# A change to a kernel

A Trainium2 kernel in raw Bass. Each change is traced through the code before it is run; then its result is given, and at the end why.

## The inputs

From the reference program:

~~~python
kernel_name = 'mk_adj_resnorm_d2_adj_r2_60d248'
~~~

The reference program's inputs, by name, type and shape:

~~~text
x: float32 [32, 256, 128]
adj: float32 [32, 256, 256]
L0_gnn_w_se: float32 [3, 128]
L0_gnn_b_se: float32 [3]
L0_gnn_conv1_w: float32 [128, 128, 1]
L0_gnn_bn1_g: float32 [128]
L0_gnn_bn1_b: float32 [128]
L0_gnn_bn1_m: float32 [128]
L0_gnn_bn1_v: float32 [128]
L0_gnn_conv2_w: float32 [128, 128, 17]
L0_gnn_bn2_g: float32 [128]
L0_gnn_bn2_b: float32 [128]
L0_gnn_bn2_m: float32 [128]
L0_gnn_bn2_v: float32 [128]
L0_gnn_w_msg: float32 [128, 128]
L0_gnn_b_msg: float32 [128]
L0_gnn_w_ih: float32 [384, 256]
L0_gnn_b_ih: float32 [384]
L0_gnn_w_hh: float32 [384, 128]
L0_gnn_b_hh: float32 [384]
L1_gnn_eps: float32 [1]
L1_gnn_W1: float32 [128, 256]
L1_gnn_b1: float32 [256]
L1_gnn_W2: float32 [256, 128]
L1_gnn_b2: float32 [128]
~~~

## The kernel

This version passes the check below. Parts that the changes do not touch are left out, as marked.

~~~python
import concourse.bass as bass
from concourse import mybir
from contextlib import ExitStack
import numpy as np
B, N, D = 32, 256, 128
TAPS = 17
HID = 256
NSE = 3
EPS = 1e-5
GB = 4
GROUPS = B // GB
P = 128
PAR = N // P
T = N // PAR
PAIRS = GB // 2
COLS = GB * N
PC = COLS // PAIRS
BLK = PC // P
TQ = T // 2
PAD = (TAPS // 2) // (2 * PAR)
TL = TQ + 2 * PAD
QC = GB * TQ
NM = (TAPS + 1) // 2
NTAP = (5, 5, 4, 5, 5, 4, 4, 4, 4)
SLOT = {("conv1", 0): 0}
# ... lines 26 to 28 left out
NSLOT = len(SLOT)
S_GATE = SLOT[("hid", 0)]
# ... lines 31 to 56 left out
def gnn_kernel(nc, t, out):
# ... lines 58 to 63 left out
    out_v = out.rearrange("(g h b) (t r) d -> g h t b (r d)", h=PAIRS, b=GB // PAIRS, r=PAR)
    ctx = ExitStack()
    with ctx:
        def sb(name, shape, dt=fp32):
            return ctx.enter_context(nc.sbuf_tensor(name, shape, dt))
        def sem(name):
            return ctx.enter_context(nc.semaphore(name))
# ... lines 71 to 80 left out
        w1raw = later_w[:, W1_AT:W1_AT + HID]
# ... lines 82 to 91 left out
        wh = sb("wh", [P, NSLOT, P], f32r)
        wl = sb("wl", [P, NSLOT, P], f32r)
        w1h = sb("w1h", [P, HID], f32r)
        w1l = sb("w1l", [P, HID], f32r)
# ... lines 96 to 98 left out
        fact = sb("fact", [P, PAR * GB, 2, NFACT])
        halfsq = sb("halfsq", [P, PAR * GB, NSE])
        facthl = sb("facthl", [P, 2, PAR * GB, QW], f32r)
        factT = sb("factT", [P, 2, N], f32r)
        msg = sb("msg", [P, PAR, GB, D])
        adjT = [sb(f"adjT{i}", [P, GB, PAR, N]) for i in range(2)]
        amat = sb("amat", [P, GB, PAR, N])
        nmph = sb("nmph", [P, COLS], f32r)
        nmpl = sb("nmpl", [P, COLS], f32r)
        h1 = sb("h1", [P, GB, PAR, 2, TL])
        dv = sb("dv", [P, 2, GB, 2, TL])
        sth = sb("sth", [P, 3, 3, GB, TL], f32r)
        stl = sb("stl", [P, 3, 3, GB, TL], f32r)
# ... lines 112 to 116 left out
        dx = sb("dx", [P, 2, GB, TL])
        usum = sb("usum", [P, GB, PAR, T])
        pre = usum
        xch = sb("xch", [P, GB, PAR, T], f32r)
        xcl = sb("xcl", [P, GB, PAR, T], f32r)
# ... lines 122 to 124 left out
        xw = sb("xw", [P, PAIRS, PC])
# ... lines 126 to 128 left out
        xn = sb("xn", [P, PAIRS, BLK, D])
# ... lines 130 to 133 left out
        ot = tail[:, HID // P * COLS:].rearrange("p (h k d) -> p h k d", h=PAIRS, k=BLK)
        c2raw = tail[:, 0:TAPS * P].rearrange("p (k o) -> p k o", k=TAPS)
        gslots = gbuf[:, :, :, :].rearrange("p a h n -> p (a h n)").rearrange("p (k o) -> p k o", o=P)
        graw, msum = gslots[:, 0:9, :], gslots[:, 9:9 + NM, :]
        qsum = adjT[1][:, :, :, :].rearrange("p b r n -> p (b r n)").rearrange("p (k o) -> p k o", o=P)
# ... lines 139 to 150 stand in the diff
        STORED = [stage(f"out{h}_stored", 16) for h in range(PAIRS)]
        XH_READY = stage("xh_ready", 2)
        XL_READY = stage("xl_ready", 2)
        C1_FULL = stage("conv1_full", 2)
# ... lines 155 to 162 stand in the diff
        BMS_READY = stage("conv_bm_ready", 1)
        ES_READY = stage("conv_m_sum_ready", 1)
        U_READY = stage("usum_ready", 2)
        G_READY = stage("conv_ab_sum_ready", 2)
        PRE_READY = stage("pre_ready", 2)
# ... lines 168 to 170 left out
        S_READY = stage("se_ready", 3)
# ... lines 172 to 202 left out
        STATS = [stage(f"stats{k}_ready", 2) for k in (1, 2)]
        VE = [stage(f"var_eps{k}_ready", 2) for k in (1, 2)]
        RSTD = [stage(f"rstd{k}_ready", 2) for k in (1, 2)]
# ... lines 206 to 216 left out
        consts_loaded = sem("consts_loaded")
        first_loaded = sem("first_loaded")
        x_pair0_loaded = sem("x_pair0_loaded")
        conv2_loaded = sem("conv2_loaded")
        gates_loaded = sem("gates_loaded")
        later_loaded = sem("later_loaded")
        exponent_set = sem("exponent_set")
        pads_zeroed = sem("pads_zeroed")
        factors_set = sem("factors_set")
        bn_var_ready = sem("bn_var_ready")
        bn_rsqrt_ready = sem("bn_rsqrt_ready")
        bn_ready = sem("bn_ready")
        prep_chain = sem("prep_chain")
        tap_pairs = sem("tap_pairs")
# ... lines 231 to 245 stand in the diff
        def msg_bank(k):
            q0, q1 = MSG_BANKS[k]
            b = fb[k] if k < 2 else cb[2]
            return b[:, 0:(q1 - q0) * MSGW].rearrange("p (q c) -> p q c", c=MSGW)
        msg_blocks = msg[:, :, :, :].rearrange("p r b d -> p (r b) d")
        def flat(ap):
            return ap.rearrange("p b r n -> p (b r n)")
        def full(ap):
            return ap.bitcast(fp32)
# ... lines 255 to 276 left out
        def bank(kind, h, c, k=0):
            if c is None:
                n = {"gate": 4 * h + k, "y": Y_TILE + h, "agg": AGG_TILE + h, "hid": HID_TILE + 2 * h + k,
                     "out": OUT_TILE + h}[kind]
                return bb[n % 3][:, part(c)]
            return LAST_BANKS[LAST_TILES.index((kind, item(h, c), k)) % 8][:, part(c)]
        CONV_AT = ((0, 0), (1, 0), (1, 1), (0, 1), (2, 0), (2, 1), (0, 0), (1, 0), (1, 1))
        def conv_half(n):
            b, half = CONV_AT[n]
            return cb[b][:, half * QC:(half + 1) * QC]
# ... lines 287 to 292 left out
        def by_graph(ap):
            return ap.rearrange("p q (b m) -> p b q m", b=GB)
        def stream_odd(st):
            return (h1[:, :, 1, 1, :], dv[:, 0, :, 1, :], dv[:, 1, :, 1, :])[st]
        def stream_even(st):
            return (h1[:, :, 1, 0, :], dv[:, 0, :, 0, :], dv[:, 1, :, 0, :])[st]
        def one_on(ap):
            return bass.AP(ap.tensor, ap.offset + 1, ap.ap)
# ... lines 301 to 311 left out
        def _(sp):
            def load_x(g, u):
                done(sp.dma_start(xv[u][:, :], x_v[g, :, :]), X_LOADED)
            def load_adj(g, u):
                done(sp.dma_start(flat(adjT[u][:, :, :, :]), adj_v[g, :, :]), ADJ_LOADED)
            def store(g, h, c=None):
                wait(sp, OT_READY, g, item(h, c) + 1)
                q = slice(part_blocks(c).start, part_blocks(c).stop)
                dst = out_v[g, h, :, c:c + 1, :] if halved(c) else out_v[g, h, :, :, :]
                done(sp.dma_start(dst, ot[:, h, q, :].rearrange("p (b r) d -> p b (r d)", r=PAR)), STORED[h])
            def prologue():
                sp.dma_start(first_w[:, :], t["first"]).then_inc(first_loaded, 16)
                sp.dma_start(xv[0][:, cols(0)], x_v[0, :, cols(0)]).then_inc(x_pair0_loaded, 16)
                done(sp.dma_start(xv[0][:, cols(1)], x_v[0, :, cols(1)]), X_LOADED)
                sp.dma_start(c2raw[:, 0:5, :], t["conv2"][:, 0:5, :]).then_inc(conv2_loaded, 16)
                sp.dma_start(c2raw[:, 5:9, :], t["conv2"][:, 5:9, :]).then_inc(conv2_loaded, 16)
                sp.dma_start(later_w[:, :], t["later"]).then_inc(later_loaded, 16)
                sp.wait_ge(conv2_loaded, 64)
                wait(sp, X_LOADED, 0, 16)
                load_x(1, 1)
# ... lines 332 to 338 stand in the diff
                if front:
                    wait(sp, XWX_READY, gb, 2)
                    load_x(s + 1, 1 - u)
                    wait(sp, AGG_FULL, gb, 2)
                    wait(sp, A_READY, s, 1)
# ... lines 344 to 346 left out
            def last(g, u):
                for h, c in LAST_ITEMS:
                    store(g, h, c)
                wait(sp, STORED[0], g, 16)
                wait(sp, STORED[1], g, 32)
            run(sp, prologue, steady, last)
        @block.gpsimd
        def _(pool):
            def split_diff(g, st):
                ev, od = stream_even(st), stream_odd(st)
                if st == 0:
                    wait(pool, H1_READY, g, 2)
                else:
                    wait(pool, DV_READY, g, (1, 3)[st - 1])
                if st == 0:
                    wait(pool, ST_READY[2], g - 1, 2)
                else:
# ... lines 364 to 369 stand in the diff
                done(pool.tensor_tensor(dv[:, 0, :, :, :], h1[:, :, 0, :, :], h1[:, :, 1, :, :], ALU.subtract), DV_READY)
            def diff_b(g):
                wait(pool, ST_READY[2], g - 1, 1)
                done(pool.tensor_tensor(dv[:, 1, :, 0, :], h1[:, :, 0, 1, :], h1[:, :, 1, 0, :], ALU.subtract), DV_READY)
                done(pool.tensor_tensor(dv[:, 1, :, 1, :], one_on(h1[:, :, 0, 0, :]), h1[:, :, 1, 1, :],
                                        ALU.subtract), DV_READY)
# ... lines 376 to 379 left out
            def residual(g, u, h, c=None):
                wait(pool, XW_READY, g, item(h, c) + 1)
                done(pool.tensor_tensor(xw[:, h, part(c)], xw[:, h, part(c)], xv[u][:, part_cols(h, c)], ALU.mult),
                     XWX_READY)
            def add_b2(g, h, c=None):
# ... lines 385 to 387 left out
                done(pool.tensor_tensor(ot[:, h, q, :], xn[:, h, q, :],
                                        b2bc.unsqueeze(1).to_broadcast([P, len(part_blocks(c)), D]), ALU.add), XNB_READY)
            def mask(g, u, b):
                wait(pool, E_READY, g, b + 1)
                wait(pool, ADJ_LOADED, g, 16)
                done(pool.tensor_tensor(amat[:, b, :, :], amat[:, b, :, :], adjT[u][:, b, :, :], ALU.mult),
                     A_READY)
# ... lines 395 to 399 left out
            def prologue():
# ... lines 401 to 403 left out
                pool.memset(h1[:, :, :, :, :], 0.0).then_inc(pads_zeroed, 1)
                pool.memset(full(facthl[:, :, :, :]), 0.0).then_inc(factors_set, 1)
                pool.memset(fact[:, :, :, :], 1.0).then_inc(factors_set, 1)
                pool.wait_ge(exponent_set, 1)
# ... lines 408 to 435 stand in the diff
                    add_diagonal(0, 0, b)
            def steady(s, u, front):
                gb, gm = s - 1, s
                residual(gb, 1 - u, 0)
                split_diff(gm, 2)
# ... lines 441 to 445 left out
                for b in range(GB):
                    mask(gm, u, b)
                rsqrt(1, gb, 0)
                rsqrt(1, gb, 1)
                if front:
                    split_diff(s + 1, 0)
                    diff_a(s + 1)
                    split_diff(s + 1, 1)
                    diff_b(s + 1)
                for b in range(GB):
# ... lines 456 to 469 left out
        def _(act):
            def high(dst, src, name):
                done(act.activation(dst, src, ACT.Copy), name)
            def x_high(g, u):
                wait(act, X_LOADED, g, 16)
                for h in range(PAIRS):
                    high(xh[u][:, cols(h)], xv[u][:, cols(h)], XH_READY)
            def h1_out(g, h, ahead=False):
                if h == 0:
                    wait(act, DV_READY, g - 1, 3)
                    wait(act, DX_READY[0], g - 1, 2)
                    wait(act, ST_READY[0], g - 1, 1)
                wait(act, C1_FULL, g, h + 1)
                done(act.activation(h1[:, 2 * h:2 * h + 2, :, :, PAD:PAD + TQ].rearrange("p b r q m -> p (b r) q m"),
                                    conv1_bank(h, ahead)[:, :].rearrange("p (c m q) -> p c q m", c=GB, q=2), ACT.Relu,
                                    bias=bn[:, 2:3], scale=bn[:, 0:1]), H1_READY)
            def odd_high(g, st):
                if st == 0:
                    wait(act, H1_READY, g, 2)
                else:
                    wait(act, DV_READY, g, (1, 3)[st - 1])
                wait(act, CONV_FULL[3 * st + 2], g - 1, 1)
                high(sth[:, st, 0, :, :], stream_odd(st), STH_READY[st])
            def diff_high(g, st):
                wait(act, DX_READY[st], g, 2)
                high(sth[:, st, 1:3, :, :].rearrange("p k b t -> p (k b t)"),
                     dx[:, :, :, :].rearrange("p k b t -> p (k b t)"), STH_READY[st])
            def mm_out(g):
                wait(act, CONV_FULL[0], g, 1)
                wait(act, G_READY, g - 1, 2)
                done(act.activation(mms[:, :], conv_half(0), ACT.Identity, bias=bn[:, 5:6], scale=bn[:, 3:4]), MMS_READY)
            def am_out(g):
                wait(act, CONV_FULL[3], g, 1)
                wait(act, G_READY, g - 1, 1)
                done(act.activation(ams[:, :], conv_half(3), ACT.Copy, scale=bn[:, 3:4]), AMS_READY)
            def bm_out(g):
                wait(act, CONV_FULL[6], g, 1)
                wait(act, ES_READY, g, 1)
                done(act.activation(bms[:, :], conv_half(6), ACT.Copy, scale=bn[:, 3:4]), BMS_READY)
            def factors_out(g):
                wait(act, FT_FULL, g, 1)
                done(act.activation(factT[:, :, :].rearrange("p s n -> p (s n)"), fb[0][:, :], ACT.Copy), FT_READY)
            def exps(g, b):
                wait(act, DIST_FULL, g, b + 1)
                done(act.activation(amat[:, b, :, :].rearrange("p r n -> p (r n)"), fb[b % 2][:, :], ACT.Exp,
                                    scale=2.0), E_READY)
# ... lines 516 to 522 left out
            def gates(g, h, c=None):
                wait(act, HN_FULL, g, item(h, c) + 1)
                done(act.activation(ghn[:, h, part(c)], bank("gate", h, c, 1), ACT.Identity,
                                    bias=gbias[:, 2:3], scale=0.5), GHN_READY)
                wait(act, R_FULL, g, item(h, c) + 1)
                done(act.activation(tr[:, h, part(c)], bank("gate", h, c, 0), ACT.Tanh,
                                    bias=gbias[:, 0:1], scale=0.5), TR_READY)
                wait(act, Z_FULL, g, item(h, c) + 1)
                done(act.activation(tz[:, h, part(c)], bank("gate", h, c, 2), ACT.Tanh,
                                    bias=gbias[:, 1:2], scale=0.5), TZ_READY)
                wait(act, TZ_READY, g, item(h, c) + 1)
                done(act.activation(xw[:, h, part(c)], tz[:, h, part(c)], ACT.Identity, bias=three[:, 0:1]), XW_READY)
# ... lines 535 to 537 left out
            def xconv_high(g, par):
                wait(act, PRE_READY, g, par + 1)
                done(act.activation(xch[:, :, par, :], pre[:, :, par, :], ACT.Relu), XCH_READY)
            def h_high(g, h, c=None):
                wait(act, AGG_FULL, g, item(h, c) + 1)
                high(hh[:, h, part(c)], bank("agg", h, c), HH_READY)
# ... lines 544 to 549 left out
            def hidden(g, h, c=None):
                for f in range(2):
                    wait(act, W1_FULL, g, 2 * item(h, c) + f + 1)
                    done(act.activation(hid[:, h, f, part(c)], bank("hid", h, c, f), ACT.Relu,
                                        bias=vec[:, B1 + f:B1 + f + 1]), HID_READY)
            def tap_high(n):
                k = SLOT[(n, 0)]
                act.activation(wh[:, k:k + NTAP[n], :], traw[n], ACT.Copy).then_inc(w_high, 1)
            def prologue():
# ... lines 559 to 562 left out
                act.activation(wh[:, 0, :], c1raw, ACT.Copy).then_inc(w_high, 1)
                act.wait_ge(x_pair0_loaded, 16)
                high(xh[0][:, cols(0)], xv[0][:, cols(0)], XH_READY)
                wait(act, X_LOADED, 0, 16)
                high(xh[0][:, cols(1)], xv[0][:, cols(1)], XH_READY)
                act.wait_ge(pads_zeroed, 1)
# ... lines 569 to 614 stand in the diff
                for k in range(3):
                    msg_out(gm, k)
                odd_high(gm, 1)
                gates(gb, 0)
                diff_high(gm, 1)
                factors_out(gm)
                gates(gb, 1)
                odd_high(gm, 2)
                diff_high(gm, 2)
                am_out(gm)
                if front:
                    x_high(gf, 1 - u)
                bm_out(gm)
                exps(gm, 0)
                exps(gm, 1)
                xconv_high(gm, 0)
                h_high(gb, 0)
                h_high(gb, 1)
                exps(gm, 2)
                exps(gm, 3)
# ... lines 635 to 639 left out
                if front:
                    h1_out(gf, 1)
                    odd_high(gf, 0)
                    nmp_high(gm, 1)
                    diff_high(gf, 0)
                    xconv_high(gm, 1)
                else:
                    xconv_high(gm, 1)
# ... lines 648 to 651 left out
            def last(g, u):
                gates(g, 0, WHOLE)
                out_norm(g - 1, 0)
                gates(g, 1, 0)
                out_norm(g - 1, 1)
                gates(g, 1, 1)
# ... lines 658 to 665 left out
        def _(dve):
            def low(dst, src, hi, name):
                done(dve.tensor_tensor(dst, src, full(hi), ALU.subtract), name)
# ... lines 669 to 671 left out
            def odd_low(g, st):
                wait(dve, STH_READY[st], g, 1)
                low(stl[:, st, 0, :, :], stream_odd(st), sth[:, st, 0, :, :], ST_READY[st])
            def diff_low(g, st):
                wait(dve, STH_READY[st], g, 2)
                low(stl[:, st, 1:3, :, :].rearrange("p k b t -> p (k b t)"), dx[:, :, :, :].rearrange("p k b t -> p (k b t)"),
                    sth[:, st, 1:3, :, :].rearrange("p k b t -> p (k b t)"), ST_READY[st])
            def messages(g, k):
                q0, q1 = MSG_BANKS[k]
                m = msg_bank(k)
                wait(dve, MSG_FULL, g, k + 1)
                wait(dve, NMP_FULL, g - 1, 2)
                done(dve.tensor_tensor(msg_blocks[:, q0:q1, :], m[:, :, 0:D],
                                       bmsg.unsqueeze(1).to_broadcast([P, q1 - q0, D]), ALU.add), MSUM_READY)
                done(dve.tensor_tensor(fact[:, q0:q1, :, 1:1 + NSE],
                                       m[:, :, D:D + NSE].unsqueeze(2).to_broadcast([P, q1 - q0, 2, NSE]),
                                       bse.unsqueeze(1).unsqueeze(1).to_broadcast([P, q1 - q0, 2, NSE]), ALU.add), S_READY)
            def sides(at, step):
                a = facthl[:, 0, :, at:at + NFACT]
                return bass.AP(a.tensor, a.offset, [a.ap[0], a.ap[1], [PAR * GB * QW + step, 2], [1, NFACT]])
            def factors(g):
                wait(dve, S_READY, g, 3)
                s = fact[:, :, 0, 1:1 + NSE]
                done(dve.scalar_tensor_tensor(halfsq[:, :, :], s, -0.5, s, ALU.mult, ALU.mult), SSQ_READY)
                u = bass.AP(fact[:, :, :, :].tensor, fact[:, 0, 0, 1 + NSE:2 + NSE].offset,
                            [fact[:, :, :, :].ap[0], [2 * NFACT, PAR * GB], [1, 2]])
                wait(dve, SSQ_READY, g, 1)
                done(dve.tensor_reduce(u, halfsq[:, :, :].unsqueeze(2).to_broadcast([P, PAR * GB, 2, NSE]),
                                       mybir.AxisListType.X, ALU.add), U_SE_READY)
                wait(dve, U_SE_READY, g, 1)
                wait(dve, FT_FULL, g - 1, 1)
                done(dve.tensor_copy(sides(0, 0), fact[:, :, :, :]), FHI_READY)
                wait(dve, FHI_READY, g, 1)
                done(dve.tensor_tensor(sides(NFACT, NFACT), fact[:, :, :, :], full(sides(0, 0)), ALU.subtract),
                     FLO_READY)
                done(dve.tensor_copy(sides(2 * NFACT, -NFACT), full(sides(0, 0))), FACT_READY)
            def nmp_low(g, h):
                wait(dve, NH_READY, g, h + 1)
                low(nmpl[:, cols(h)], fb[h][:, :], nmph[:, cols(h)], NL_READY)
            def m_sum(g):
                wait(dve, CONV_FULL[2], g, 1)
                wait(dve, MMS_READY, g, 1)
                wait(dve, PRE_READY, g - 1, 2)
                done(dve.scalar_tensor_tensor(esum[:, :, :], conv_pair(1), bn[:, 3:4],
                                              mms[:, :].unsqueeze(1).to_broadcast([P, 2, QC]), ALU.mult, ALU.add), ES_READY)
            def x_sum(g, u, par):
                wait(dve, ES_READY, g, 1)
# ... lines 719 to 721 left out
            def g_sum(g, par):
                if par == 0:
                    wait(dve, CONV_FULL[5], g, 1)
                    wait(dve, AMS_READY, g, 1)
                else:
                    wait(dve, CONV_FULL[8], g, 1)
                    wait(dve, BMS_READY, g, 1)
# ... lines 729 to 737 left out
            def xconv_low(g, par):
                wait(dve, XCH_READY, g, par + 1)
                done(dve.scalar_tensor_tensor(xcl[:, :, par, :], pre[:, :, par, :], 0.0, full(xch[:, :, par, :]),
                                              ALU.max, ALU.subtract), XCL_READY)
            def gates(g, u, h, c=None):
# ... lines 743 to 748 left out
                done(dve.tensor_tensor(ghn[:, h, part(c)], bank("gate", h, c, 3), ghn[:, h, part(c)], ALU.add), T2_READY)
            def gates_end(g, h, c=None):
# ... lines 751 to 754 left out
                done(dve.tensor_tensor(tr[:, h, part(c)], tr[:, h, part(c)], xw[:, h, part(c)], ALU.add), Y2_READY)
            def norm_stats(k, g, h, c, src):
                q0, q1 = part_blocks(c).start, part_blocks(c).stop
                for q in range(q0, q1, 2):
                    last = dve.bn_stats(stats[:, k, h, q:q + 2, :].rearrange("p q s -> p (q s)"),
                                        src(q, q + 2).rearrange("p (q d) -> p d q", q=2))
# ... lines 761 to 764 left out
            def y_block(h, c):
                tile, q0 = bank("y", h, c), part_blocks(c).start
# ... lines 767 to 772 left out
            def y_apply(g, h, c=None):
                src = y_block(h, c)
                wait(dve, RSTD[0], g, item(h, c) + 1)
                for q in part_blocks(c):
                    last = dve.tensor_scalar(xn[:, h, q, :], src(q, q + 1), stats[:, 0, h, q, 1:2], rstd[:, 0, h, q:q + 1],
                                             ALU.subtract, ALU.mult)
                done(last, XN_READY)
            def h_low(g, h, c=None):
                wait(dve, HH_READY, g, item(h, c) + 1)
                low(hl[:, h, part(c)], bank("agg", h, c), hh[:, h, part(c)], HL_READY)
            def out_stats(g, h, c=None):
# ... lines 784 to 786 left out
                done(dve.tensor_tensor(row, bank("out", h, c), row, ALU.add), V_READY)
# ... lines 788 to 794 left out
            def prologue():
                n = [0]
                def link(ins):
                    n[0] += 1
                    ins.then_inc(prep_chain, 1)
                    dve.wait_ge(prep_chain, n[0])
                def w_low_part(dst, src, hi, k):
                    dve.wait_ge(w_high, k)
# ... lines 803 to 809 stand in the diff
                w_low_part(wl[:, 0, :], c1raw, wh[:, 0, :], 1)
                dve.wait_ge(bn_rsqrt_ready, 1)
                for k in range(2):
                    c = 3 * k
                    link(dve.tensor_tensor(bn[:, c:c + 1], rs[:, k:k + 1], vec[:, 4 * k:4 * k + 1], ALU.mult))
                    link(dve.tensor_tensor(bn[:, c + 1:c + 2], bn[:, c:c + 1], vec[:, 4 * k + 2:4 * k + 3], ALU.mult))
                    ins = dve.tensor_tensor(bn[:, c + 2:c + 3], vec[:, 4 * k + 1:4 * k + 2], bn[:, c + 1:c + 2], ALU.subtract)
                ins.then_inc(bn_ready, 1)
# ... lines 818 to 824 left out
                dve.tensor_tensor(msum[:, 0:NM - 1, :], c2raw[:, 0:TAPS - 1:2, :], c2raw[:, 1:TAPS:2, :],
                                  ALU.add).then_inc(tap_pairs, 1)
                dve.tensor_copy(msum[:, NM - 1, :], c2raw[:, TAPS - 1, :])
                dve.tensor_copy(qsum[:, 4:10:5, :], c2raw[:, TAPS - 1:TAPS, :].to_broadcast([P, 2, P]))
                dve.wait_ge(tap_pairs, 1)
# ... lines 830 to 872 stand in the diff
                    messages(gm, k)
                factors(gm)
                odd_low(gm, 1)
                gates(gb, 1 - u, 0)
                diff_low(gm, 1)
                gates_end(gb, 0)
                m_sum(gm)
                gates(gb, 1 - u, 1)
                y_stats(gb, 0)
                odd_low(gm, 2)
# ... lines 883 to 885 left out
                diff_low(gm, 2)
# ... lines 887 to 893 left out
                xconv_low(gm, 0)
# ... lines 895 to 899 left out
                nmp_low(gm, 0)
                if front:
                    odd_low(gf, 0)
                    nmp_low(gm, 1)
                    g_sum(gm, 1)
                    diff_low(gf, 0)
# ... lines 906 to 908 left out
                    xconv_low(gm, 1)
                else:
                    g_sum(gm, 1)
                    pre_sum(gm, 1)
                    xconv_low(gm, 1)
                    nmp_low(gm, 1)
                    out_shift(gb, 0)
                    out_shift(gb, 1)
            def last(g, u):
                gates(g, u, 0, WHOLE)
                gates_end(g, 0, WHOLE)
                gates(g, u, 1, 0)
                y_stats(g, 0, WHOLE)
                gates_end(g, 1, 0)
                gates(g, u, 1, 1)
# ... lines 924 to 938 left out
        def _(pe):
            def products(bank, terms, first=True, last=True):
                todo = [(a, b) for (ah, al, bh, bl) in terms for (a, b) in ((ah, bh), (ah, bl), (al, bh))]
                for k, (a, b) in enumerate(todo):
                    ins = pe.matmul(bank, a, b, start=first and k == 0, stop=last and k == len(todo) - 1)
                return ins
            def weights(name, k):
                i = SLOT[(name, k)]
                return wh[:, i, :], wl[:, i, :]
            def taps(g, n, k0=0, k1=None):
                st, kind = n // 3, n % 3
                k1 = NTAP[n] if k1 is None else k1
                if k0 == 0:
                    wait(pe, ST_READY[st], g, 1 if kind == 0 else 2)
                    if n == 0:
                        wait(pe, H1_READY, g, 2)
                    elif n == 1:
                        wait(pe, G_READY, g - 1, 2)
                    elif n == 3:
                        wait(pe, MMS_READY, g, 1)
                    elif n == 4:
                        wait(pe, S_READY, g, 3)
                    elif n == 6:
                        wait(pe, AMS_READY, g, 1)
                    elif n == 7:
                        wait(pe, ES_READY, g, 1)
                bank = conv_half(n).rearrange("p (b t) -> p b t", t=TQ)
                for k in range(k0, k1):
                    ins = products(bank, [weights(n, k) + (sth[:, st, kind, :, k:k + TQ], stl[:, st, kind, :, k:k + TQ])],
# ... lines 968 to 973 stand in the diff
                wait(pe, XL_READY, g, h + 1)
                done(products(conv1_bank(h, ahead)[:, :], [weights("conv1", 0) + (xh[u][:, cols(h)], xl[u][:, cols(h)])]), C1_FULL)
            def messages(g, u):
                wait(pe, XL_READY, g, 2)
                for k, (q0, q1) in enumerate(MSG_BANKS):
                    if k < 2:
                        wait(pe, NL_READY, g - 1, k + 1)
                    else:
                        wait(pe, H1_READY, g, 1)
                    m = msg_bank(k)
                    for q in range(q0, q1):
                        c = (q % GB * PAR + q // GB) * P
                        ins = pe.matmul(m[:, q - q0, :], xv[u][:, c:c + P], wmsg_se, start=True, stop=True)
                    done(ins, MSG_FULL)
            def factors(g):
                wait(pe, FACT_READY, g, 1)
                for s in range(2):
                    for r in range(PAR):
                        a = facthl[:, s, r * GB:(r + 1) * GB, :].rearrange("p b c -> p (b c)")
                        o = (s * PAR + r) * P
                        ins = pe.transpose(fb[0][:, o:o + P], full(a), ident)
                done(ins, FT_FULL)
            def distances(g, b):
# ... lines 997 to 1001 left out
                for rm in range(PAR):
                    ins = pe.matmul(fb[b % 2][:, rm * N:(rm + 1) * N], factT[k, 0, rm * P:(rm + 1) * P],
                                    factT[k, 1, :], start=True, stop=True)
                done(ins, DIST_FULL)
            def gather(tile, c, lhs, rhs):
                for k, b in enumerate((c,) if halved(c) else range(2)):
                    for rm in range(PAR):
                        ins = pe.matmul(tile[:, k * N:(k + 1) * N], lhs(b, rm), rhs(b, rm), start=rm == 0,
                                        stop=rm == PAR - 1)
                return ins
# ... lines 1012 to 1017 left out
            def gates(g, u, h, c=None):
# ... lines 1019 to 1023 left out
                r, hn, z, inn = (bank("gate", h, c, k) for k in range(4))
# ... lines 1025 to 1027 left out
                elif i == 2 or c is None:
# ... lines 1029 to 1033 left out
                elif i == 2 or c is None:
# ... lines 1035 to 1038 left out
                done(products(r, [weights("conv", 0) + xc], first=False), R_FULL)
# ... lines 1040 to 1044 left out
                elif i == 2:
                    wait(pe, TR_READY, g, 2)
                done(products(inn, [weights("nmp", 2) + nm, weights("conv", 2) + xc]), IN_FULL)
            def y_transpose(g, h, c=None):
# ... lines 1049 to 1054 left out
                for k, q in enumerate(part_blocks(c)):
                    ins = pe.transpose(bank("y", h, c)[:, k * P:(k + 1) * P], tr[:, h, q * P:(q + 1) * P], ident)
                done(ins, Y_FULL)
            def aggregate(g, u, h, c=None):
# ... lines 1059 to 1061 left out
                elif h == 0:
# ... lines 1063 to 1065 left out
                done(gather(bank("agg", h, c), c, lambda b, rm: xn[:, h, PAR * b + rm, :],
                            lambda b, rm: adjT[u][:, 2 * h + b, rm, :]), AGG_FULL)
            def mlp1(g, h, c=None):
                i = item(h, c)
                for f in range(2):
# ... lines 1071 to 1076 left out
                    done(products(bank("hid", h, c, f),
                                  [(w1h[:, f * P:(f + 1) * P], w1l[:, f * P:(f + 1) * P],
                                    hh[:, h, part(c)], hl[:, h, part(c)])]), W1_FULL)
            def mlp2(g, h, c=None):
# ... lines 1081 to 1084 left out
                for k, q in enumerate(part_blocks(c)):
                    for f in range(2):
                        ins = pe.matmul(bank("out", h, c)[:, k * P:(k + 1) * P], hid[:, h, f, q * P:(q + 1) * P],
                                        w2[:, f, :], start=f == 0,
                                        stop=f == 1)
                done(ins, W2_FULL)
            def prologue():
                pe.wait_ge(w_low, 1)
                conv1(0, 0, 0)
# ... lines 1094 to 1138 stand in the diff
                taps(gm, 5)
                taps(gm, 6)
                distances(gm, 0)
                distances(gm, 1)
                aggregate(gb, ub, 0)
                taps(gm, 7, 0, 2)
# ... lines 1145 to 1148 left out
                taps(gm, 7, 2, 3)
                mlp1(gb, 1)
                mlp2(gb, 0)
                taps(gm, 7, 3)
                mlp2(gb, 1)
                if front:
                    conv1(gf, ub, 0)
                nmp(gm, 0)
                if front:
                    conv1(gf, ub, 1)
                    taps(gm, 8, 0, 1)
                    nmp(gm, 1)
                    taps(gm, 8, 1)
                else:
                    taps(gm, 8)
                    nmp(gm, 1)
            def last(g, u):
                gates(g, u, 0, WHOLE)
                gates(g, u, 1, 0)
                y_transpose(g, 0, WHOLE)
                gates(g, u, 1, 1)
# ... lines 1170 to 1184 left out
def kernel(**inputs):
# ... lines 1186 to 1191 left out
    for name, a in laid_out({n: inputs[n] for n in _INS}).items():
        arrays[f"in_{name}_dram"] = a
        aps[name] = nc.dram_tensor(f"in_{name}_dram", a.shape, _mybir.dt.from_np(a.dtype), kind="ExternalInput").ap()
    out = nc.dram_tensor("out_0_dram", (B, N, D), _mybir.dt.float32, kind="ExternalOutput").ap()
# ... lines 1196 to 1198 left out
~~~

## The check

Each version is built for the chip and then run in the instruction-level simulator with its race detector on. The run must end, and the outputs must be finite and agree with the reference within bounds. A version can fail by a data race, a semaphore race, a deadlock, NaN or inf, wrong values, a read of memory that it has not written, or a refusal by the build. The simulator fills memory that was never written with NaN and refuses most reads of bytes that still belong to an earlier tile. The race detector takes semaphore waits and drains, with what follows from them, as order. Queue order serves between TensorE's matmuls and transposes, except in the row-tile case below; on another engine it does not order a compute instruction's write after an earlier compute instruction's read, whatever the distance. It also counts as data races, when nothing orders them, two engines on one PSUM bank and 32-partition quadrant, reads included; two matmuls from different row tiles of one tiling mode into one bank and quadrant; and two Pool instructions in which different Q7 cores both read or both write the same 16 partitions, the cores being counted from each operand's start partition. A wait on an engine's compute instruction covers its earlier compute instructions. Most reads of SBUF or PSUM bytes last written under another tensor's name are refused, padding included.

## Change 1, to the kernel above

~~~diff
--- before.py
+++ after.py
@@ -139,12 +139,18 @@
         traw = (qsum[:, 0:5, :], msum[:, 0:NM:2, :], msum[:, 1:NM:2, :],
                 qsum[:, 5:10, :], c2raw[:, 0:TAPS:4, :], c2raw[:, 2:TAPS:4, :],
                 qsum[:, 10:14, :], c2raw[:, 1:TAPS:4, :], c2raw[:, 3:TAPS:4, :])
+        dx0 = [dx] + [t.rearrange("p (k b t) -> p k b t", k=2, b=GB) for t in
+                      (xn[:, :, :, :].rearrange("p h q d -> p (h q d)")[:, 0:2 * GB * TL],
+                       xw[:, :, :].rearrange("p h n -> p (h n)")[:, 0:2 * GB * TL])]
+        W_ORDER = ("conv1", 0, 1, 2, "gates", "w1", 3, 6, 4, 5, 7, 8)
+        def w_count(name):
+            return W_ORDER.index(name) + 1
         fb = [ctx.enter_context(nc.psum_tensor(f"front{i}", [P, PC], fp32)) for i in range(2)]
         bb = [ctx.enter_context(nc.psum_tensor(f"back{i}", [P, PC], fp32)) for i in range(3)]
         cb = [ctx.enter_context(nc.psum_tensor(f"conv{i}", [P, PC], fp32)) for i in range(3)]
         count = {}
-        def stage(name, per_group):
-            count[name] = (sem(name), per_group)
+        def stage(name, per_group, first=0):
+            count[name] = (sem(name), per_group, first)
             return name
         X_LOADED = stage("x_loaded", 16)
         ADJ_LOADED = stage("adj_loaded", 16)
@@ -155,8 +161,8 @@
         H1_READY = stage("h1_ready", 2)
         DV_READY = stage("h1_diff_ready", 3)
         DX_READY = [stage(f"diff{n}_split_ready", 2) for n in "MAB"]
-        STH_READY = [stage(f"stream{n}_high_ready", 2) for n in "MAB"]
-        ST_READY = [stage(f"stream{n}_ready", 2) for n in "MAB"]
+        STH_READY = [stage(f"stream{n}_high_ready", 2, 1) for n in "MAB"]
+        ST_READY = [stage(f"stream{n}_ready", 2, 1) for n in "MAB"]
         CONV_FULL = [stage(f"sub{n}_full", 1) for n in range(9)]
         MMS_READY = stage("conv_mm_ready", 1)
         AMS_READY = stage("conv_am_ready", 1)
@@ -231,15 +237,14 @@
         tap_sums = sem("tap_sums")
         w_high = sem("w_high")
         w_low = sem("w_low")
-        w_gate_low = sem("w_gate_low")
         tap_sums_ab = sem("tap_sums_ab")
         def wait(eng, name, g, j):
-            s, per = count[name]
-            v = g * per + j
+            s, per, first = count[name]
+            v = (g - first) * per + j
             if not (isinstance(v, int) and v <= 0):
                 eng.wait_ge(s, v)
         def done(ins, name):
-            s, per = count[name]
+            s, per, _ = count[name]
             ins.then_inc(s, 16 if per == 16 else 1)
         def blocks(ap):
             return ap.rearrange("p (k c) -> p k c", c=P)
@@ -332,7 +337,8 @@
                 load_adj(0, 0)
                 sp.dma_start(graw, t["gates"]).then_inc(gates_loaded, 16)
                 wait(sp, A_READY, 0, 1)
-                sp.wait_ge(w_low, 10)
+                wait(sp, CONV_FULL[6], 0, 1)
+                sp.wait_ge(w_low, w_count(6))
                 load_adj(1, 1)
             def steady(s, u, front):
                 gb = s - 1
@@ -364,6 +370,14 @@
                     wait(pool, ST_READY[st - 1], g, 2)
                 done(pool.tensor_tensor(dx[:, 0, :, :], ev, od, ALU.subtract), DX_READY[st])
                 done(pool.tensor_tensor(dx[:, 1, :, :], one_on(ev), od, ALU.subtract), DX_READY[st])
+            def first_diff(st):
+                ev, od = stream_even(st), stream_odd(st)
+                if st == 0:
+                    wait(pool, H1_READY, 0, 2)
+                else:
+                    wait(pool, DV_READY, 0, (1, 3)[st - 1])
+                done(pool.tensor_tensor(dx0[st][:, 0, :, :], ev, od, ALU.subtract), DX_READY[st])
+                done(pool.tensor_tensor(dx0[st][:, 1, :, :], one_on(ev), od, ALU.subtract), DX_READY[st])
             def diff_a(g):
                 wait(pool, H1_READY, g, 2)
                 wait(pool, ST_READY[1], g - 1, 1)
@@ -408,28 +422,24 @@
                 pool.wait_ge(bn_var_ready, 1)
                 pool.tensor_tensor(rs[:, :], rs[:, :], minus_half[:, 0:2], ALU.pow).then_inc(bn_rsqrt_ready, 1)
                 pool.wait_ge(pads_zeroed, 1)
-                split_diff(0, 0)
                 pool.wait_ge(conv2_loaded, 64)
                 pool.tensor_tensor(qsum[:, 5:9, :], c2raw[:, 0:TAPS - 1:4, :], c2raw[:, 2:TAPS:4, :],
                                    ALU.add).then_inc(tap_sums_ab, 1)
+                first_diff(0)
                 diff_a(0)
-                split_diff(0, 1)
+                first_diff(1)
+                diff_b(0)
                 pool.tensor_tensor(qsum[:, 10:14, :], c2raw[:, 1:TAPS:4, :], c2raw[:, 3:TAPS:4, :],
                                    ALU.add).then_inc(tap_sums_ab, 1)
-                diff_b(0)
-                mask(0, 0, 0)
-                mask(0, 0, 1)
-                split_diff(0, 2)
-                mask(0, 0, 2)
-                mask(0, 0, 3)
+                first_diff(2)
+                for b in range(GB):
+                    mask(0, 0, b)
+                wait(pool, CONV_FULL[2], 0, 1)
                 split_diff(1, 0)
-                pool.wait_ge(w_high, 11)
-                pool.tensor_tensor(wl[:, S_GATE:S_GATE + 9, :], graw, full(wh[:, S_GATE:S_GATE + 9, :]),
-                                   ALU.subtract).then_inc(w_gate_low, 1)
-                pool.wait_ge(w_high, 12)
-                pool.tensor_tensor(w1l[:, :], w1raw, full(w1h[:, :]), ALU.subtract).then_inc(w_gate_low, 1)
+                wait(pool, CONV_FULL[4], 0, 1)
                 diff_a(1)
                 split_diff(1, 1)
+                wait(pool, CONV_FULL[7], 0, 1)
                 diff_b(1)
                 pool.wait_ge(bn_ready, 3)
                 for b in range(GB):
@@ -569,46 +579,38 @@
                 act.wait_ge(bn_ready, 1)
                 h1_out(0, 0)
                 h1_out(0, 1)
-                odd_high(0, 0)
                 act.wait_ge(tap_sums, 1)
                 tap_high(0)
-                tap_high(1)
-                diff_high(0, 0)
-                tap_high(2)
-                act.wait_ge(tap_sums_ab, 1)
-                tap_high(3)
-                odd_high(0, 1)
-                factors_out(0)
-                tap_high(4)
-                tap_high(5)
-                mm_out(0)
-                exps(0, 0)
-                exps(0, 1)
-                diff_high(0, 1)
-                x_high(1, 1)
-                exps(0, 2)
-                exps(0, 3)
-                act.wait_ge(tap_sums_ab, 2)
-                tap_high(6)
-                tap_high(7)
-                tap_high(8)
-                odd_high(0, 2)
-                am_out(0)
                 for k in range(3):
                     msg_out(0, k)
-                diff_high(0, 2)
+                tap_high(1)
+                mm_out(0)
+                x_high(1, 1)
+                factors_out(0)
+                tap_high(2)
+                for b in range(GB):
+                    exps(0, b)
                 act.wait_ge(gates_loaded, 16)
                 act.activation(wh[:, S_GATE:S_GATE + 9, :], graw, ACT.Copy).then_inc(w_high, 1)
+                act.activation(w1h[:, :], w1raw, ACT.Copy).then_inc(w_high, 1)
+                am_out(0)
+                act.wait_ge(tap_sums_ab, 2)
+                tap_high(3)
+                tap_high(6)
+                wait(act, CONV_FULL[0], 0, 1)
                 h1_out(1, 0, True)
                 h1_out(1, 1, True)
                 odd_high(1, 0)
+                xconv_high(0, 0)
                 bm_out(0)
-                act.activation(w1h[:, :], w1raw, ACT.Copy).then_inc(w_high, 1)
-                xconv_high(0, 0)
                 diff_high(1, 0)
                 nmp_high(0, 0)
                 nmp_high(0, 1)
                 xconv_high(0, 1)
+                tap_high(4)
+                tap_high(5)
+                tap_high(7)
+                tap_high(8)
             def steady(s, u, front):
                 gb, gm, gf = s - 1, s, s + 1
                 mm_out(gm)
@@ -803,7 +805,7 @@
                     dve.tensor_tensor(dst, src, full(hi), ALU.subtract).then_inc(w_low, 1)
                 def tap_low(n):
                     k = SLOT[(n, 0)]
-                    w_low_part(wl[:, k:k + NTAP[n], :], traw[n], wh[:, k:k + NTAP[n], :], 2 + n)
+                    w_low_part(wl[:, k:k + NTAP[n], :], traw[n], wh[:, k:k + NTAP[n], :], w_count(n))
                 dve.wait_ge(first_loaded, 16)
                 dve.tensor_scalar(rs[:, 0:1], vec[:, BN1_V:BN1_V + 1], EPS, None, ALU.add)
                 dve.tensor_scalar(rs[:, 1:2], vec[:, BN2_V:BN2_V + 1], EPS, None, ALU.add).then_inc(bn_var_ready, 1)
@@ -830,43 +832,38 @@
                 dve.tensor_tensor(qsum[:, 0:4, :], msum[:, 0:NM - 1:2, :], msum[:, 1:NM:2, :], ALU.add).then_inc(tap_sums, 1)
                 dve.wait_ge(later_loaded, 16)
                 dve.wait_ge(factors_set, 2)
-                messages(0, 0)
+                for k in range(3):
+                    messages(0, k)
+                factors(0)
                 tap_low(0)
-                odd_low(0, 0)
-                messages(0, 1)
-                messages(0, 2)
-                factors(0)
-                tap_low(1)
-                diff_low(0, 0)
-                tap_low(2)
-                tap_low(3)
-                odd_low(0, 1)
-                tap_low(4)
-                tap_low(5)
-                m_sum(0)
-                diff_low(0, 1)
                 x_low(1, 1, 0)
                 x_low(1, 1, 1)
-                tap_low(6)
-                odd_low(0, 2)
-                tap_low(7)
-                tap_low(8)
-                diff_low(0, 2)
+                tap_low(1)
+                tap_low(2)
+                m_sum(0)
+                w_low_part(wl[:, S_GATE:S_GATE + 9, :], graw, wh[:, S_GATE:S_GATE + 9, :], w_count("gates"))
+                w_low_part(w1l[:, :], w1raw, w1h[:, :], w_count("w1"))
                 x_sum(0, 0, 0)
                 x_sum(0, 0, 1)
                 g_sum(0, 0)
                 pre_sum(0, 0)
+                tap_low(3)
+                tap_low(6)
                 odd_low(1, 0)
+                xconv_low(0, 0)
                 diff_low(1, 0)
                 nmp_low(0, 0)
-                xconv_low(0, 0)
                 dve.wait_ge(consts_loaded, 16)
                 dve.scalar_tensor_tensor(diag[:, :], ident, vec[:, EPS1:EPS1 + 1], ident,
                                          ALU.mult, ALU.add).then_inc(bn_ready, 1)
-                nmp_low(0, 1)
                 g_sum(0, 1)
                 pre_sum(0, 1)
+                nmp_low(0, 1)
                 xconv_low(0, 1)
+                tap_low(4)
+                tap_low(5)
+                tap_low(7)
+                tap_low(8)
             def steady(s, u, front):
                 gb, gm, gf = s - 1, s, s + 1
                 for k in range(3):
@@ -968,6 +965,31 @@
                                    first=k == 0, last=k == NTAP[n] - 1)
                 if k1 == NTAP[n]:
                     done(ins, CONV_FULL[n])
+            def first_taps(n):
+                st, kind = n // 3, n % 3
+                if kind != 0:
+                    wait(pe, DX_READY[st], 0, 2)
+                elif st == 0:
+                    wait(pe, H1_READY, 0, 2)
+                else:
+                    wait(pe, DV_READY, 0, (1, 3)[st - 1])
+                if n == 0:
+                    pe.wait_ge(tap_sums, 1)
+                elif n == 3:
+                    pe.wait_ge(tap_sums_ab, 1)
+                    wait(pe, MMS_READY, 0, 1)
+                elif n == 4:
+                    wait(pe, S_READY, 0, 3)
+                elif n == 6:
+                    pe.wait_ge(tap_sums_ab, 2)
+                    wait(pe, AMS_READY, 0, 1)
+                elif n == 7:
+                    wait(pe, ES_READY, 0, 1)
+                src = stream_odd(st) if kind == 0 else dx0[st][:, kind - 1, :, :]
+                bank = conv_half(n).rearrange("p (b t) -> p b t", t=TQ)
+                for k in range(NTAP[n]):
+                    ins = pe.matmul(bank, traw[n][:, k, :], src[:, :, k:k + TQ], start=k == 0, stop=k == NTAP[n] - 1)
+                done(ins, CONV_FULL[n])
             def conv1(g, u, h, ahead=False):
                 if not ahead:
                     wait(pe, G_READY, g - 1, 1) if h == 0 else wait(pe, BMS_READY, g - 1, 1)
@@ -1094,45 +1116,42 @@
                 conv1(0, 0, 1)
                 pe.wait_ge(later_loaded, 16)
                 messages(0, 0)
-                pe.wait_ge(w_low, 2)
-                taps(0, 0)
+                first_taps(0)
+                first_taps(1)
                 pe.wait_ge(consts_loaded, 16)
                 factors(0)
-                pe.wait_ge(w_low, 3)
-                taps(0, 1)
+                first_taps(2)
                 distances(0, 0)
                 distances(0, 1)
-                pe.wait_ge(w_low, 4)
-                taps(0, 2)
+                first_taps(3)
                 distances(0, 2)
                 distances(0, 3)
-                pe.wait_ge(w_low, 5)
-                taps(0, 3)
-                pe.wait_ge(w_low, 6)
-                taps(0, 4)
-                pe.wait_ge(w_low, 7)
-                taps(0, 5)
+                first_taps(4)
+                first_taps(5)
                 conv1(1, 1, 0, True)
                 conv1(1, 1, 1, True)
-                pe.wait_ge(w_low, 8)
-                taps(0, 6)
-                pe.wait_ge(w_low, 9)
-                taps(0, 7)
+                first_taps(6)
+                first_taps(7)
                 nmp(0, 0)
-                pe.wait_ge(w_low, 10)
-                taps(0, 8)
+                first_taps(8)
                 nmp(0, 1)
-                pe.wait_ge(w_gate_low, 2)
             def steady(s, u, front):
                 gb, gm, gf, ub = s - 1, s, s + 1, 1 - u
+                first = isinstance(s, int) and s == 1
+                if first:
+                    pe.wait_ge(w_low, w_count(2))
                 taps(gm, 0)
                 taps(gm, 1)
                 taps(gm, 2)
                 messages(gm, u)
+                if first:
+                    pe.wait_ge(w_low, w_count("w1"))
                 gates(gb, ub, 0)
                 factors(gm)
                 gates(gb, ub, 1)
                 y_transpose(gb, 0)
+                if first:
+                    pe.wait_ge(w_low, w_count(8))
                 taps(gm, 3)
                 taps(gm, 4)
                 y_transpose(gb, 1)
~~~

### Trace

1. Hunks in order.
   - `dx0`: three homes for the group-0 differences, in `dx`, `xn` and `xw`. `W_ORDER`/`w_count` number the weight splits.
   - `stage` gains `first`. `STH_READY` and `ST_READY` count from group 1.
   - `w_gate_low` goes.
   - SP gates `load_adj(1,1)` on `CONV_FULL[6]` and `w_count(6)`.
   - Pool: `first_diff`, a reordered prologue, waits on `CONV_FULL[2]`, `[4]`, `[7]`. The gate and w1 low parts leave Pool.
   - Act: the group-0 `odd_high`/`diff_high` go, and the tap splits are reordered.
   - DVE: `tap_low` uses `w_count`, the group-0 lows go, and the gate and w1 lows arrive.
   - PE: `first_taps` multiplies raw fp32 taps by raw streams. `steady` waits on `w_low` when s is 1.

2. Sizes and names. T=128, TQ=64, PAD=8//4=2, TL=68, so `2*GB*TL`=544 elements. `xn` flat is 2*4*128=1024 and `xw` flat is 2*512=1024, so both slices fit. The views keep the names `xn` and `xw`, and Pool writes all 544 elements in two halves before PE reads them under the same name. Uninitialised bytes are not reached: PE reads `src[:, :, k:k+TQ]` with k at most 4, and 4+64=68.

3. Operands of `first_taps`. `traw[n][:, k, :]` is [128,128] and the stream slice is [128,4,64], 256 columns. The destination is half a 512-column bank. Both operands come from arrays printed without `f32r` where their declarations show, and `messages` already issues the same unsplit kind of matmul. Each half starts with `start=k == 0`. That clears the whole bank's bits, but the halves of a bank are accumulated one after another, so a finished half loses only bits, not data.

4. Are the raw taps written before PE reads them? Tap 0 uses `qsum[0:5]`. `tap_sums` is raised by the DVE add after the copies of `qsum[4:10:5]` and `msum[NM-1]`, and one wait covers DVE's earlier instructions. Taps 1 and 2 are in `msum`, behind the same wait. Tap 3 waits `tap_sums_ab` 1, tap 6 waits 2. Taps 4, 5, 7 and 8 read `c2raw`, and Pool passed `conv2_loaded` 64 before raising `tap_sums_ab` 1. Order is inherited in every case.

5. Streams. n=0 waits H1 2; n=1 and n=2 wait `DX_READY[0]` 2; n=3 waits DV 1, which is `diff_a(0)`; n=6 waits DV 3, which is `diff_b(0)`. `first_diff(1)` waits DV 1 and `first_diff(2)` DV 3, both raised earlier on Pool, so its read-after-write is by semaphore.

6. PSUM banks. n0 and n3 share cb[0]: n3 waits `MMS_READY`, after Act read half 0. n6 waits `AMS_READY`. n4 in cb[2] waits `S_READY` 3, after the third message bank is read by DVE; that wait covers the MSUM add before it. n7 waits `ES_READY`, after `m_sum` read cb[1]. n8 and n5 follow on PE. These are the waits that `taps` carries.

7. The removed `ST_READY` protection at group 0. With `first`=1, `wait(..., g-1, 2)` for g=1 gives (0-1)*2+2=0 and is skipped, so each use needs a substitute.
   - `split_diff(1,0)` overwrites `dx`; PE's n=1 and n=2 read it; `CONV_FULL[2]` stands ahead of it.
   - `diff_a(1)` overwrites `dv[:,0]`, read by n=3 and by `first_diff(1)`. `CONV_FULL[4]` covers n=3 and, since n=4 waited `DX_READY[1]` 2, Pool's own earlier reads, which queue order would not.
   - `diff_b(1)` overwrites `dv[:,1]`; `CONV_FULL[7]` covers n=6 and `first_diff(2)` likewise.
   - `h1_out(1,0)` overwrites `h1`, read by n=0, `first_diff(0)`, `diff_a` and `diff_b`. `CONV_FULL[0]`, `DX_READY[0]` 2 and DV 3 all stand before it.

8. Group 1 values: `odd_high(1,0)` raises `STH_READY[0]` to 1 and `odd_low` waits (1-1)*2+1=1. `split_diff(1,1)` waits `ST_READY[0]` 2, from `diff_low(1,0)`. Group 2's `split_diff(2,0)` waits `ST_READY[2]` at 0*2+2=2. The counts agree with the first producers being group 1.

9. Weight counts. Act raises `w_high` for conv1, 0, 1, 2, gates, w1, 3, 6, 4, 5, 7, 8. DVE lowers in the same order. `W_ORDER` gives 1 to 12 identically, so w1 is 6, tap 6 is 8, tap 8 is 12.

10. Reuse of the raw storage.
   - `qsum` is `adjT[1]`. `load_adj(1,1)` waits `w_low` 8: the lows of 0, 3 and 6 are done, and through `w_high` Act's reads. `CONV_FULL[6]` covers PE.
   - `graw` and `msum` lie in `gbuf`, whose other users' layout is left out. If the gate tiles are there, their Act writes follow HN_FULL, behind PE's `w_count("w1")`=6, which covers taps 1, 2 and the gates.
   - `c2raw` lies in `tail`. The hidden writes follow W1_FULL, and PE waited 12 before `taps(gm, 3)`; Pool's `add_b2`, the first to write the output tile, waits `XN_READY`, which DVE raises after `tap_low(4)`.

11. `xw` and `xn` reuse: Act's first write of `xw` waits Z_FULL, issued after `first_taps(8)` on PE. `y_apply` writes `xn` after RSTD, which descends from Y_FULL. PE's own waits on `DX_READY` carry Pool's writes along.

12. Does `steady` take an int 1? `run` is left out, so how the loop is emitted cannot be read. The `isinstance(s, int)` guard suits a first trip given as a plain number, and nothing printed contradicts that.

13. Deadlock trace.
   - Act reaches `mm_out(0)` after `msg_out`, which needs DVE's messages, now first on DVE. PE issues messages before n0.
   - DVE `x_low(1)` needs `x_high`, which follows `mm_out`, which needs n0: no cycle.
   - PE n3 needs MMS. Its `distances(0,2)` may need exps 0, whose distances are issued before n3. `conv1(1)` needs `x_low`, whose inputs are early.
   - Pool's masks need exps, which need only distances. `h1_out(1)` needs `conv1(1)`, behind n5, which needs `first_diff(1)`.
   - `diff_high(1,0)` needs Pool past the masks and `CONV_FULL[2]`, both available. `xconv_high(0,0)` needs `pre_sum(0,0)`, which DVE issues before `tap_low(3)`.
   - `g_sum(0,1)` needs n8 and BMS; Act raises BMS before it waits on `diff_high`. Taps 4, 5, 7 and 8 end both queues without needing PE's steady part. The chain drains.

14. Moved lows: `w1raw` is in `later_w`. DVE waited `later_loaded`, and Act inherits it through MSUM in `msg_out`, whose body is left out; DVE's own wait closes the DVE side. `graw` reaches DVE through `w_high` 5, after Act's `gates_loaded` wait.

15. Weighing: no fault was found. The riskiest new accesses are Pool's group-1 overwrites of `dx` and `dv` under PE's raw reads, closed by `wait(pool, CONV_FULL[2], 0, 1)`, `[4]` and `[7]`. Group 0's sub-convolutions are computed in plain fp32, not as split products, so values should hold. What remains is in left-out lines (`run`, `conv1_bank`, any other unpacking of `count`). The forecast is that it passes.

Verdict before the run: it passes the check (chance of passing: 82 in 100).

### Result

The version failed with a data race.

~~~text
PsumBankConflict: PSUM bank conflict (core 0): PE WRITE(conv0) and the earlier Activation READ(conv0) both use PSUM bank 5, partitions 0-31, and nothing orders them: the earlier instruction is Activation instruction #32 and engine PE is only synchronized with Activation instructions through #30.
Prior Instruction I-689 : ACT Activation wait:S[conv_m_sum_ready]>=1 out=[dt.float32@mms_set:[[256, 128], [1, 256]]] in=[dt.float32@conv0_set:[[512, 128], [1, 256]], 0, dt.float32@bn_set+3:[[6, 128], [1, 1]], 0] func=ActivationFunctionType.Copy  update:S[conv_bm_ready]++1
Current Instruction I-2400 :  PE Matmult wait:S[h1_ready]>=4 out=[dt.float32@conv0_set:[[512, 128], [1, 256]]] in=[dt.float32r@sth_set:[[2448, 128], [68, 4], [1, 64]], dt.float32r@wh_set+128:[[6400, 128], [1, 128]]] start_tensor_calc=True stop_tensor_calc=False tile_size=(128, 128) tile_position=(0, 0) 
~~~

## Trying a fix

The PE write to `conv0` is `taps(1, 0)`: `h1_ready>=4` is `wait(pe, H1_READY, 1, 2)`. The Activation read is `bm_out(0)`, #32. `CONV_AT` puts sub-convolutions 0 and 6 in one half of `cb[0]`. PE's `ST_READY[0]` wait reaches Act through `odd_high(1, 0)`, #30; `xconv_high(0, 0)` and `bm_out(0)` follow. `w_count(2)` is 4, an earlier split still. Elsewhere `conv1` waits on `BMS_READY` of the group before, but `ahead=True` skips it. The removed `pe.wait_ge(w_gate_low, 2)` carried this order: it needed `w_high` 12, raised after `bm_out(0)`. A repair must hold PE for `BMS_READY` before `taps(1, 0)`; the prologue's end, where the lost wait stood, does so once. `taps(1, 1)` already waits `G_READY` 2 for `cb[1]`, covering `cb[2]` for `messages` too.

~~~diff
--- before.py
+++ after.py
@@ -1136,4 +1136,5 @@
                 first_taps(8)
                 nmp(0, 1)
+                wait(pe, BMS_READY, 0, 1)
             def steady(s, u, front):
                 gb, gm, gf, ub = s - 1, s, s + 1, 1 - u
~~~

With `BMS_READY` at 1, PE stands behind `bm_out(0)` and, through it, the earlier Act reads of `cb[0]`. No deadlock follows: `bm_out(0)` needs `CONV_FULL[6]`, `ES_READY` and, through `xconv_high(0, 0)`, `pre_sum(0, 0)`, all fed by PE work before the wait. No count changes. The remaining risk is another order that `w_gate_low` carried for the back half, in left-out waits of `gates` or `nmp`; the printed accesses show none, so passing is likely. Chance of passing: 83 in 100.

The patched version passed the check.

The run confirms that the added wait on `BMS_READY` closes the reported pair and that the prologue drains; the patched version was not run on a chip. It cures the fault: the wait is on the read itself. The word "must" in the try is too strong. The first trip's block in `steady` is another place for the wait, and issuing `bm_out(0)` before `odd_high(1, 0)` on Act would let the `ST_READY[0]` wait that `taps(1, 0)` already has cover the read; neither was run. That `G_READY` 2 covers `cb[2]` rests partly on the left-out body of `g_sum`.

## Why change 1 failed

Engines have to be ordered on one PSUM bank and quadrant, reads included: the check says so, and the Trainium skill's page on PSUM states that such an overlap raises `PSUM_COLLISION` and that colliding reads mostly return wrong data. Here the two also use the same 256 columns, so the write could replace values that `bm_out(0)` had not yet read. Before the change Pool raised `w_gate_low` to 2 only after the `w1h` split, which Act issued right after `bm_out(0)`. The change deletes that wait and moves the split ahead of `bm_out(0)`.

The trace in hindsight. What step 6 says of the `first_taps` calls holds, but it stops short. It followed bank reuse only as far as those calls, down to "n8 and n5 follow on PE". It gave n6 its `AMS_READY` wait, but did not ask who reads n6 last before the first `steady` trip takes that half again.

Step 1 noted that `w_gate_low` goes, and no later step listed what the deleted wait ordered by inheritance. Step 10 took up the new wait on `w_count("w1")` only for the reuse of raw weight storage. That wait stands after `taps(gm, 0)`, and in the new Act order the `w1h` split precedes `bm_out(0)`, so it could not cover the read even if it stood earlier.

Step 15 is false where it says that what remains is in left-out lines. The printed code showed the gap: `taps` has no `BMS_READY` wait for n=0. In later groups the `conv1` call without `ahead` supplies `wait(pe, BMS_READY, g - 1, 1)`.

To carry over. When a change deletes a wait or reorders the producer's queue ahead of it, list every earlier instruction that the wait covered by inheritance, and see that each access that relied on it still has an order. For PSUM, check the accesses of different engines to one bank and quadrant against each other, reads and the other half of the bank included, also from the prologue into the first loop trip.
